# A change to a kernel

A Trainium2 kernel in raw Bass. Each change is traced through the code before it is run; then its result is given, and at the end why.

## The inputs

From the reference program:

~~~python
kernel_name = 'mk_recurrent_d2_jaxref_r8_86a2d3'
~~~

The reference program's inputs, by name, type and shape:

~~~text
L0_attn_x: float32 [8, 512, 128]
L0_attn_ln_w: float32 [4, 128]
L0_attn_ln_b: float32 [4, 128]
L0_attn_log_dt: float32 [4, 128]
L0_attn_A_re_log: float32 [4, 128, 32]
L0_attn_A_im: float32 [4, 128, 32]
L0_attn_C_re: float32 [4, 128, 32]
L0_attn_C_im: float32 [4, 128, 32]
L0_attn_D_skip: float32 [4, 128]
L0_attn_W_out: float32 [4, 256, 128]
L0_attn_b_out: float32 [4, 256]
L0_ffn_weight_fp8: float32 [128, 128]
L0_ffn_bias: float32 [128]
L0_ffn_input_scale: float32 [1]
L0_ffn_weight_scale: float32 [1]
L1_attn_time_decay: float32 [128, 1]
L1_attn_time_first: float32 [128, 1]
L1_attn_time_mix: float32 [1, 1, 128]
L1_attn_Wk: float32 [128, 128]
L1_attn_Wv: float32 [128, 128]
L1_attn_Wr: float32 [128, 128]
L1_attn_Wo: float32 [128, 128]
L1_ffn_gate_w: float32 [8, 128]
L1_ffn_shared_gate: float32 [256, 128]
L1_ffn_shared_up: float32 [256, 128]
L1_ffn_shared_down: float32 [128, 256]
L1_ffn_r_gate: float32 [8, 256, 128]
L1_ffn_r_up: float32 [8, 256, 128]
L1_ffn_r_down: float32 [8, 128, 256]
~~~

## The kernel

This version passes the check below. Parts that the changes do not touch are left out, as marked.

~~~python
from contextlib import ExitStack
import numpy as np
import concourse.bass as bass
from concourse import mybir
P = 128
ARENA = 28944
B, T, H = 8, 512, 128
C = T // P
NL, NM = 4, 32
NSMALL, NBIG = 32, 16
NPOW = NSMALL + NBIG
QH = 16
NQ = H // QH
NK = 3
E, F = 8, 256
# ... lines 16 to 24 left out
CW = 4 * NK * P + T + P
# ... lines 26 to 32 left out
def build(nc, d):
    with ExitStack() as ctx:
# ... lines 35 to 42 left out
        spectra = sb("spectra", [P, NL, C, NK, H])
# ... lines 44 to 53 left out
        w_gate = sb("w_gate", [P, E])
# ... lines 55 to 60 left out
        ker = const[:, 3 * P:6 * P].rearrange("p (k f) -> p k f", k=NK)
        ker2 = const[:, 6 * P:9 * P].rearrange("p (k f) -> p k f", k=NK)
        inv = const[:, 9 * P:12 * P].rearrange("p (k t) -> p k t", k=NK)
        tri = const[:, 12 * P:12 * P + T]
        strict = const[:, 12 * P + T:12 * P + T + P]
        class Carve:
            def __init__(self, at):
                self.at = at
            def __call__(self, *shape):
                n = int(np.prod(shape))
# ... lines 71 to 93 left out
        spectra_flat = spectra[:, :, :, :, :].rearrange("p a b c d -> p (a b c d)")
# ... lines 95 to 114 left out
        acc = cut(2, NK, C * H)
        tmp = cut(NK * H * 6)
        y = cut(2, T)
        th = cut(2, C, H)
        prod = cut(2, C, H)
# ... lines 120 to 124 left out
        th8 = th
        idle = sb("idle", [P, 4])
        assert cut.at <= kgen_end
        tmps, at = [None], 0
        for dist in range(1, C):
            n = (C - dist) * H
            tmps.append(tmp[:, at:at + NK * n].rearrange("p (k n) -> p k n", k=NK))
            at += NK * n
# ... lines 133 to 135 left out
        x1 = x_again
# ... lines 137 to 141 left out
        xT = cut(2, T)
# ... lines 143 to 149 left out
        s_num = cut(T + 1)
        s_den = cut(T + 1)
# ... lines 152 to 172 left out
        oh16 = sb("oh16", [P, C * E], BF16)
        cum16 = sb("cum16", [P, E], BF16)
# ... lines 175 to 182 left out
        strict16 = sb("strict16", [P, P], BF16)
        ones16 = sb("ones16", [P, P], BF16)
# ... lines 185 to 199 left out
        zbank = pb("zbank", [P, NK, T])
        glbank = pb("glbank", [P, 2, T])
        ybank = [pb("ybank0", [P, T]), pb("ybank1", [P, T])]
# ... lines 203 to 247 left out
        z_ready = sem("z_ready")
        conv_step = sem("conv_step")
        far_step = sem("far_step")
        y_psum = sem("y_psum")
        y_ready = sem("y_ready")
        glu_psum = sem("glu_psum")
        glu_tanh = sem("glu_tanh")
        glu_ready = sem("glu_ready")
        h_ready = sem("h_ready")
# ... lines 257 to 262 left out
        x1_step = sem("x1_step")
        nstats = sem("nstats")
# ... lines 265 to 267 left out
        xT_ready = sem("xT_ready")
# ... lines 269 to 273 left out
        logit_psum = sem("logit_psum")
        place_step = sem("place_step")
# ... lines 276 to 290 left out
        masks_ready = sem("masks_ready")
        rank_psum = sem("rank_psum")
# ... lines 293 to 315 left out
        PLACE = 12
        CONV = 6
        block = ctx.enter_context(nc.Block())
        PIECES = [(l, k) for l in range(1, NL) for k in range(NK + 1)]
# ... lines 320 to 328 left out
        def k_par(k):
            return par["u"]
        def run_steps(eng, step):
            for k in range(4):
                par["u"] = k % 2
                step(k)
            with eng.Fori(2, NL * B // 2 - 2) as i:
                for u in range(2):
                    par["u"] = u
                    step(2 * i + u)
            for k in range(NL * B - 4, NL * B + 2):
                par["u"] = k % 2
                step(k)
        def behind(k, back):
            return not isinstance(k, int) or 0 <= k - back < NL * B
        def ahead(k, more):
            return not isinstance(k, int) or k + more < NL * B
        def of(n, t):
            return t[:, n // B] if isinstance(n, int) else t[:, ds(n // B)].squeeze(1)
# ... lines 348 to 355 left out
        def follows(n, ahead):
            return not isinstance(n, int) or n + ahead < B
        def run_tiles(eng, step):
            def at(k, u, rounds):
                step(k, u, lambda back: rounds * 2 + (u - back) // 4)
# ... lines 361 to 367 left out
        def live(k, back):
            return not isinstance(k, int) or 0 <= k - back < NT
        def at_least(n, v):
            return not isinstance(n, int) or n >= v
        @block.sync
        def _(sp):
# ... lines 374 to 387 left out
            sp.dma_start(w_gate[:, :], d["w_gate"]).then_inc(wts_in, 16)
# ... lines 389 to 414 left out
            for b in range(B):
                sp.wait_ge(final_step, b + 1)
                sp.dma_start(d["out"][:, b, :, :], x1[:, b, :, :]).then_inc(out_s, 16)
            sp.wait_ge(out_s, 16 * B)
        @block.gpsimd
        def _(pool):
# ... lines 421 to 444 left out
            for half in range(2):
                cs = slice(half * H // 2, (half + 1) * H // 2)
                for j, (lo, n) in enumerate(((0, NSMALL), (NSMALL, NBIG))):
                    pool.tensor_tensor(decay[:, cs, lo:lo + n],
                                       small[:, 1 + j, cs].unsqueeze(2).broadcast_to([P, H // 2, n]),
                                       iota[:, lo:lo + n].unsqueeze(1).broadcast_to([P, H // 2, n]),
                                       ALU.mult).then_inc(pool_chain, 1)
            def turns_of(q):
# ... lines 453 to 455 left out
                for j, (lo, n) in enumerate(((0, NSMALL), (NSMALL, NBIG))):
                    rate = small[:, 3 + j, QH * q:QH * (q + 1)]
                    pool.tensor_tensor(turns[:, u, :, lo:lo + n],
                                       rate.unsqueeze(2).broadcast_to([P, QH, n]),
                                       iota[:, lo:lo + n].unsqueeze(1).broadcast_to([P, QH, n]),
# ... lines 461 to 464 left out
            for q in range(NQ):
# ... lines 466 to 469 left out
                pool.tensor_tensor(vbd_im[:, q % 2, :, :, :], v_im[:, q % 2, :, :].unsqueeze(2).broadcast_to(shape),
                                   cols[:, 11:11 + NL].unsqueeze(1).unsqueeze(3).broadcast_to(shape),
# ... lines 472 to 499 left out
            def first_residual(n):
                pool.wait_ge(h_ready, B + (NL - 1) * B + n + 1)
                if at_least(n, 1):
                    pool.wait_ge(x1_step, 2 * n)
                else:
                    pool.wait_ge(x_again_in, 16)
                hb, gb, xb = (t[:, n, :, :] if isinstance(n, int) else t[:, ds(n), :, :].squeeze(1) for t in (h, g0, x1))
                sgc = sg.rearrange("p (c h) -> p c h", c=C)
                pool.tensor_tensor(sgc, hb, gb, ALU.mult).then_inc(x1_step, 1)
                pool.wait_ge(x1_step, 2 * n + 1)
                pool.tensor_tensor(xb, xb, sgc, ALU.add).then_inc(x1_step, 1)
            def step(k):
                u = k_par(k)
                if ahead(k, 0):
                    pool.wait_ge(conv_step, CONV * k + 2)
                    two = tmps[2][:, :, H:2 * H]
                    pool.tensor_tensor(two, two, tmps[3], ALU.add).then_inc(far_step, 1)
                if ahead(k, 2):
                    pool.wait_ge(zn_ready, C * (k + 1))
                    rstd(lstats, lrstd, k + 2, u)
                elif k + 2 - NL * B < 2:
                    pool.wait_ge(zn_ready, C * (k + 1))
                    rstd(nstats, nrstd, k + 2 - NL * B, u)
                if behind(k, 2):
                    n = k - 2
                    pool.wait_ge(glu_ready, n + 1)
                    hb = h[:, ds(n % B), :, :].squeeze(1) if not isinstance(n, int) else h[:, n % B, :, :]
                    pool.tensor_tensor(hb, hb, prod[:, u, :, :], ALU.add).then_inc(h_ready, 1)
                if not ahead(k, 4) and ahead(k, 1):
                    first_residual(k - (NL * B - 4))
            for n in range(2):
                rstd(lstats, lrstd, n, n)
            run_steps(pool, step)
            def scaled(n, u):
# ... lines 534 to 541 left out
                pool.tensor_tensor(xs[:, u, :, 0:H], xn1[:, u, :, :],
                                   sc[:, u, 1, :].unsqueeze(2).broadcast_to([P, C, H]), ALU.mult).then_inc(xs_ready, 1)
                pool.tensor_tensor(xs[:, u, :, H], id_f[:, ds(n * C, C)], pconst[:, 6, :], ALU.mult).then_inc(xs_ready, 1)
            def scatter(n, u):
                pool.wait_ge(place_step, PLACE * (n + 1))
# ... lines 547 to 551 left out
            for n in range(B):
                u = n % 2
                if n + 2 < B:
                    rstd(nstats, nrstd, n + 2, u)
# ... lines 556 to 567 left out
            for b in range(B):
                pool.wait_ge(gated, b + 1)
                pool.tensor_tensor(x1[:, b, :, :], x1[:, b, :, :], gat[:, b, :, :], ALU.add).then_inc(final_step, 1)
        @block.scalar
        def _(act):
# ... lines 573 to 584 left out
            def evacuate_taps(q):
                u = q % 2
                bank = (zbank if u == 0 else glbank)[0:NSMALL, 0:2, :]\
# ... lines 588 to 614 left out
            def take_piece(l, k):
                if k < NK:
                    act.wait_ge(spec_psum, NK * l + k + 1)
                    nc.scalar.copy(spectra[:, l, :, k, :], zbank[:, k, :].rearrange("p (d h) -> p d h", d=C))\
                        .then_inc(spec_ready, 1)
                else:
                    act.wait_ge(resp_psum, l + 1)
                    act.activation(resp_high[:, l, :], ybank[1][:, :], ACT.Identity,
# ... lines 623 to 627 left out
            def x_norm_of(n, u):
                act.wait_ge(xrstd, RSTD * (n + 1))
                normalize(h[:, ds(n), :, :].squeeze(1), x_in[:, ds(n), :, :].squeeze(1), u, (x_norm, h_ready))
            def make_zn(n, u):
                act.wait_ge(lrstd, RSTD * (n + 1))
                if not isinstance(n, int) or n >= 2:
                    act.wait_ge(z_ready, n - 1)
                hb = h[:, ds(n % B), :, :].squeeze(1) if not isinstance(n, int) else h[:, n % B, :, :]
                normalize(zn[:, u, :, :], hb, u, (zn_ready, zn_ready))
            def x_part(n, u, more, pieces=((), ())):
# ... lines 638 to 642 left out
                nc.scalar.copy(q8T[:, u, :], ybank[0][:, :]).then_inc(q8T_ready, 1)
# ... lines 644 to 652 left out
            for k in range(NK + 1):
# ... lines 654 to 658 left out
            def norm1(n, u):
# ... lines 660 to 662 left out
                normalize(xn1[:, u, :, :], x1[:, ds(n), :, :].squeeze(1), u, (xn1_ready, xn1_ready))
            def take_turned(n, u):
                act.wait_ge(xn1_turned, n + 1)
                nc.scalar.copy(xT[:, u, :], ybank[0][:, :]).then_inc(xT_ready, 1)
            def step(k):
                u = k_par(k)
                if ahead(k, 1):
                    make_zn(k + 1, 1 - u)
                elif k + 1 - NL * B < 2:
                    norm1(k + 1 - NL * B, 1 - u)
                if behind(k, 1):
                    n = k - 1
                    act.wait_ge(y_psum, n + 1)
                    if not (isinstance(n, int) and n < 2):
                        act.wait_ge(glu_psum, n - 1)
                    act.activation(y[:, 1 - u, :], ybank[1 - u][:, :], ACT.Gelu_apprx_tanh).then_inc(y_ready, 1)
                if behind(k, 2):
                    n = k - 2
                    act.wait_ge(glu_psum, n + 1)
                    if not (isinstance(n, int) and n < 2):
                        act.wait_ge(glu_ready, n - 1)
                    act.activation(th[:, u, :, :],
                                   glbank[:, :, :].rearrange("p a (c o) -> p (a c) o", c=2)[:, :, H:2 * H],
                                   ACT.Tanh, scale=0.5).then_inc(glu_tanh, 1)
                if isinstance(k, int) and k == NL * B:
                    take_turned(0, 0)
            run_steps(act, step)
            def best_tanh(n, u):
                act.wait_ge(place_step, PLACE * n + 2)
                act.activation(sc[:, u, 0, :], mx[:, u, :], ACT.Tanh, scale=0.5).then_inc(mx_tanh, 1)
            def take_outputs(n):
# ... lines 694 to 697 left out
                nc.scalar.copy(sa[:, ds(n), :, :].squeeze(1), ybank[1][:, :].rearrange("p (c h) -> p c h", c=C))\
# ... lines 699 to 701 left out
            def second(n, u):
# ... lines 703 to 708 left out
                act.activation(tr, zbank[:, 2, :], ACT.Tanh, scale=0.5).then_inc(tr_ready, 1)
                def gate_tanh(f):
# ... lines 711 to 713 left out
                    act.activation(tg, glbank[:, 0, :], ACT.Tanh, scale=0.5).then_inc(tg_ready, 1)
# ... lines 715 to 730 left out
            def step(k, u, quarter):
                if live(k, 1):
                    n = k - 1
                    act.wait_ge(gur_psum, n + 1)
                    if at_least(n, 2):
                        act.wait_ge(hr_ready, n - 1)
                    act.activation(sil[:, (u - 1) % 2, :], glbank[:, (u - 1) % 2, 0:F], ACT.Silu).then_inc(sil_ready, 1)
                if live(k, 4):
                    n = k - 4
                    act.wait_ge(y_r_psum, n + 1)
                    if at_least(n, 4):
                        act.wait_ge(stored[u % 4], 16 * quarter(4))
                    nc.scalar.copy(ytok[:, u % 4, :], (xbank[:, 0:P] if u % 2 else zbank[:, 2, 0:P])).then_inc(ytok_ready, 1)
            run_tiles(act, step)
# ... lines 745 to 748 left out
        def _(pe):
            pe.wait_ge(const_in, 32)
            for q in range(NQ):
                u = q % 2
                bank = (zbank if u == 0 else glbank)[0:NSMALL, 0:2, :]\
# ... lines 754 to 759 left out
                for c in range(QH):
                    pe.matmul(bank[:, c, :], pow_re[:, u, c, 0:NSMALL], vbd_re[:, u, c, :, :],
                              start=True, stop=False)
                    mm = pe.matmul(bank[:, c, :], pow_im[:, u, c, 0:NSMALL], vbd_im[:, u, c, :, :],
                                   start=False, stop=True)
                mm.then_inc(taps_psum, 1)
            def piece_of(l, k):
                pe.wait_ge(tapsw_ready, l + 1)
                if k < NK:
                    if l >= 1:
                        pe.wait_ge(spec_ready, NK * (l - 1) + k + 1)
                    pe.matmul(zbank[:, k, :], ker[:, k, :], taps_w[:, l, :, :], start=True, stop=False)
                    pe.matmul(zbank[:, k, H:T], ker2[:, k, :], taps_w[:, l, 0:C - 1, :],
                              start=False, stop=True).then_inc(spec_psum, 1)
                else:
                    if l >= 1:
                        pe.wait_ge(resp_split, l)
                    for c in range(C):
                        mm = pe.matmul(ybank[1][:, c * P:T], taps[:, l, c, :], tri[:, 0:T - c * P],
                                       start=(c == 0), stop=(c == C - 1))
                    mm.then_inc(resp_psum, 1)
            for k in range(NK + 1):
# ... lines 782 to 784 left out
            def x_part(n, u, past, pieces=((), ())):
# ... lines 786 to 788 left out
                for c in range(C):
                    mm = pe.transpose(ybank[0][:, c * P:(c + 1) * P], q8r[:, u, c * P:(c + 1) * P], ident[:, :])
                mm.then_inc(q8_turned, 1)
                for piece in pieces[0]:
                    piece_of(*piece)
                pe.wait_ge(q8T_ready, n + 1)
                if past:
                    pe.wait_ge(g0_ready, n)
                pe.matmul(xbank[:, :], ones3[:, :], b_ffn.unsqueeze(1).broadcast_to([3, C, H]), start=True, stop=False)
                for c in range(C):
                    mm = pe.matmul(xbank[:, c * H:(c + 1) * H], q8T[:, u, c * P:(c + 1) * P], w8[:, :],
                                   start=False, stop=(c == C - 1))
                mm.then_inc(ffn_psum, 1)
                for piece in pieces[1]:
                    piece_of(*piece)
            for n in range(B):
                x_part(n, n % 2, n > 0, pieces_at(n))
            def turn(n, u):
                pe.wait_ge(xn1_ready, C * (n + 1))
                if at_least(n, 1):
                    pe.wait_ge(place_step, PLACE * n - 4)
                for c in range(C):
                    mm = pe.transpose(ybank[0][:, c * P:(c + 1) * P], xn1[:, u, c, :], ident[:, :])
                mm.then_inc(xn1_turned, 1)
            def kvr(n):
                pe.wait_ge(xm_step, 2 * (n + 1))
                if at_least(n, 1):
                    pe.wait_ge(wkv_step, WKV * (n - 1) + 1)
                    pe.wait_ge(tr_ready, n)
# ... lines 818 to 823 stand in the diff
                u = k_par(k)
                if ahead(k, 0):
                    pe.wait_ge(zn_ready, C * (k + 1))
                    if not (isinstance(k, int) and k < 1):
                        pe.wait_ge(conv_step, CONV * k - 2)
                    for m in range(NK):
                        mm = pe.matmul(zbank[:, m, :], fwd[m], zn[:, u, :, :], start=True, stop=True)
                    mm.then_inc(z_ready, 1)
                if behind(k, 1):
                    n = k - 1
                    pe.wait_ge(conv_step, CONV * (n + 1))
                    if behind(n, 2):
                        pe.wait_ge(y_ready, n - 1)
                    pe.matmul(ybank[1 - u][:, :], ident_r[:, :], of(n, resp_high), start=True, stop=False)
                    pe.matmul(ybank[1 - u][:, :], ident_r[:, :], of(n, resp_low), start=False, stop=False)
                    for c in range(C):
                        for m in range(NK):
                            mm = pe.matmul(ybank[1 - u][:, c * P:(c + 1) * P], acc[:, 1 - u, m, c * H:(c + 1) * H],
                                           inv[:, m, :], start=False, stop=(c == C - 1 and m == NK - 1))
                    mm.then_inc(y_psum, 1)
# ... lines 844 to 850 stand in the diff
                    dyn = not isinstance(n, int)
                    wg = w_glu[:, ds(n // B), :].squeeze(1) if dyn else w_glu[:, n // B, :]
                    bg = b_glu[:, ds(n // B), :].broadcast_to([3, 2, 2 * H]) if dyn \
                        else b_glu[:, n // B:n // B + 1, :].broadcast_to([3, 2, 2 * H])
                    for a in range(2):
                        pe.matmul(glbank[:, a, :], ones3[:, :], bg, start=True, stop=False)
                        for c in range(2):
                            mm = pe.matmul(glbank[:, a, c * 2 * H:(c + 1) * 2 * H],
                                           y[:, u, (2 * a + c) * P:(2 * a + c + 1) * P], wg,
                                           start=False, stop=(c == 1))
                    mm.then_inc(glu_psum, 1)
                if isinstance(k, int) and k == NL * B:
# ... lines 863 to 874 stand in the diff
                    pe.wait_ge(fo_ready, n)
                for c in range(C):
                    for f in range(2):
                        mm = pe.matmul(xbank[:, c * H:(c + 1) * H], hs[:, u, f, c * P:(c + 1) * P], w_sd[:, f, :],
                                       start=(f == 0), stop=(f == 1))
                mm.then_inc(down_psum, 1)
                pe.wait_ge(rw_ready, n + 1)
                if at_least(n, 1):
                    pe.wait_ge(sa_ready, n)
                for c in range(C):
# ... lines 885 to 902 stand in the diff
                    if f or at_least(n, 1):
                        pe.wait_ge(ffn_step, 2 * (2 * n + f))
                    for m in range(2):
                        mm = pe.matmul(glbank[:, m, :], w_sgu[:, m, f * P:(f + 1) * P], xT[:, u, :],
                                       start=True, stop=True)
                    mm.then_inc(gu_psum, 1)
                gate_up(0)
                if follows(n, 1):
                    logits(n + 1, 1 - u)
                if at_least(n, 1):
                    outputs(n - 1, 1 - u)
                if follows(n, 1):
                    ranks(n + 1)
                gate_up(1)
                if follows(n, 1):
                    kvr(n + 1)
                if follows(n, 2):
                    turn(n + 2, u)
            run_batches(pe, second)
            outputs(B - 1, 1)
            pe.wait_ge(place_step, PLACE * B)
            pe.matmul(ybank[0][:, 0:E], ones16[:, :], cum16[:, :], start=True, stop=True).then_inc(rank_psum, 1)
            pe.wait_ge(tables_ready, 3)
            pe.wait_ge(routed_in, 16)
            pe.wait_ge(fo_ready, B)
            pe.wait_ge(sa_ready, B)
            loaded = {}
            def step(k, u, quarter):
                def expert(back):
                    if u - back not in loaded:
                        loaded[u - back] = pe.value_load(tile_e[0:1, ds(k - back)], min_val=0, max_val=E - 1)
                    return loaded[u - back]
                if u == 0:
                    loaded.clear()
                e_up = expert(1) if live(k, 1) else None
                e_down = expert(4) if live(k, 4) else None
                if live(k, 0):
                    pe.wait_ge(tiles_in[u % 4], 16 * (quarter(0) + 1))
                    if at_least(k, 2):
                        pe.wait_ge(tile_copied, k - 1)
                    pe.transpose(zbank[:, u % 2, 0:P], xtok[:, u % 4, 0:H], ident[:, :]).then_inc(tile_turned, 1)
                if live(k, 4):
                    n, e = k - 4, e_down
                    pe.wait_ge(hT_ready, n + 1)
                    if at_least(n, 2):
                        pe.wait_ge(ytok_ready, n - 1)
                    out = xbank[:, 0:P] if u % 2 else zbank[:, 2, 0:P]
                    for f in range(2):
                        mm = pe.matmul(out, hT_r[:, u % 2, f * P:(f + 1) * P],
                                       routed[:, ds(e * (2 * H) + E * 2 * F + f * H, H)], start=(f == 0), stop=(f == 1))
                    mm.then_inc(y_r_psum, 1)
                if live(k, 3):
                    n, v = k - 3, (u - 3) % 2
                    pe.wait_ge(hr_ready, n + 1)
                    if at_least(n, 2):
                        pe.wait_ge(hT_ready, n - 1)
                    for f in range(2):
                        mm = pe.transpose(ybank[v][:, f * P:(f + 1) * P], h_r[:, v, f * P:(f + 1) * P], ident[:, :])
                    mm.then_inc(hr_turned, 1)
                if live(k, 1):
                    n, v, e = k - 1, (u - 1) % 2, e_up
                    pe.wait_ge(tile_copied, n + 1)
                    if at_least(n, 2):
                        pe.wait_ge(hr_ready, n - 1)
                    pe.matmul(glbank[:, v, :], xt_r[:, v, :], routed[:, ds(e * (2 * F), 2 * F)],
                              start=True, stop=True).then_inc(gur_psum, 1)
            run_tiles(pe, step)
        @block.vector
        def _(dve):
            links = [0]
            def link(ins):
                links[0] += 1
                ins.then_inc(dve_chain, 1)
                dve.wait_ge(dve_chain, links[0])
            def tt(o, a, b, op):
                link(dve.tensor_tensor(o, a, b, op))
            def ts(o, a, s1, s2, op0, op1=None):
                link(dve.tensor_scalar(o, a, s1, s2, op0) if op1 is None
                     else dve.tensor_scalar(o, a, s1, s2, op0, op1))
            def stt(o, a, s, b, op0, op1):
                link(dve.scalar_tensor_tensor(out=o, in0=a, scalar=s, in1=b, op0=op0, op1=op1))
# ... lines 984 to 1026 left out
            link(dve.reciprocal(S[15], S[15]))
# ... lines 1028 to 1058 left out
            for q in range(NQ):
# ... lines 1060 to 1069 left out
                def coef(x):
                    return x[:, QH * q:QH * (q + 1)].unsqueeze(2).broadcast_to([P, QH, NBIG])
# ... lines 1072 to 1089 left out
            link(dve.reciprocal(idle[:, 2:3], cols[:, 9:10]))
            w16 = [bsp16[:, i, 0:NBIAS] for i in range(3)]
            link(dve.tensor_copy(w16[0], biases_raw))
            tt(bsp[:, 0, :], biases_raw, w16[0], ALU.subtract)
            link(dve.tensor_copy(w16[1], bsp[:, 0, :]))
            tt(bsp[:, 1, :], bsp[:, 0, :], w16[1], ALU.subtract)
            link(dve.tensor_copy(w16[2], bsp[:, 1, :]))
# ... lines 1097 to 1103 left out
            for l in range(NL):
                dve.tensor_tensor(taps_w[:, l, :, :], taps[:, l, :, :],
                                  ln_w_rows[:, l, :].unsqueeze(1).broadcast_to([P, C, H]),
# ... lines 1107 to 1109 left out
            def norm_stats(src, u, done):
                for c in range(C):
                    dve.bn_stats(stats[:, u, c, :], src[:, c, :]).then_inc(done, 1)
            def quantize(n, u, past):
# ... lines 1114 to 1117 left out
                dve.wait_ge(h_ready, n + 1)
# ... lines 1119 to 1136 left out
            def layer_stats(n, u):
                if not isinstance(n, int) or n >= 2:
                    dve.wait_ge(lrstd, RSTD * (n - 1))
                dve.wait_ge(h_ready, n + 1)
                hb = h[:, ds(n % B), :, :].squeeze(1) if not isinstance(n, int) else h[:, n % B, :, :]
                norm_stats(hb, u, lstats)
            def split_response(l):
                dve.wait_ge(resp_ready, l + 1)
                dve.scalar_tensor_tensor(out=resp_low[:, l, :], in0=ybank[1][:, :], scalar=cols[:, l:l + 1],
                                         in1=resp_high[:, l, :].bitcast(F32), op0=ALU.mult,
                                         op1=ALU.subtract).then_inc(resp_split, 1)
            def x_part(n, u, more, past):
                quantize(n, u, past)
                if more:
                    norm_stats(x_in[:, ds(n + 2), :, :].squeeze(1), u, xstats)
                else:
                    layer_stats(n - (B - 2), u)
                if past:
                    gate0(n - 1, 1 - u)
            dve.wait_ge(x_in_s, 16)
            for u in range(2):
                norm_stats(x_in[:, u, :, :], u, xstats)
            for n in range(B):
                x_part(n, n % 2, n + 2 < B, n > 0)
                if n % 2 == 0:
                    split_response(n // 2)
            gate0(B - 1, 1)
            dve.tensor_scalar(w_attn[:, 3, :], w_attn[:, 3, :], 0.5, None, ALU.mult).then_inc(w_half, 1)
            dve.tensor_scalar(w_sd[:, :, :], w_sd[:, :, :], 0.5, None, ALU.mult).then_inc(w_half, 1)
            ts(dcol[:, 3:4], cols[:, 4:5], -1.0, 1.0, ALU.mult, ALU.add)
            dve.wait_ge(dcols, 3)
            def mix(n, u):
                dve.wait_ge(xT_ready, n + 1)
                dve.tensor_scalar(xm, xT[:, u, :], cols[:, 4:5], None, ALU.mult).then_inc(xm_step, 1)
# ... lines 1171 to 1220 stand in the diff
                l8 = ybank[0][:, 0:C * E].rearrange("p (c e) -> p c e", c=C)
                rank = ybank[0][:, C * E:2 * C * E].rearrange("p (c e) -> p c e", c=C)
                oh = oh16[:, :].rearrange("p (c e) -> p c e", c=C)
                dve.wait_ge(logit_psum, n + 1)
                dve.tensor_copy(lt[:, :, :], l8).then_inc(place_step, 1)
                yield
                dve.wait_ge(place_step, w + 1)
                dve.tensor_reduce(mx[:, u, :], lt[:, :, :], AX, ALU.max).then_inc(place_step, 1)
                yield
                dve.wait_ge(place_step, w + 2)
                dve.tensor_tensor(pick[:, :, :], lt[:, :, :], mx[:, u, :].unsqueeze(2).broadcast_to(cE),
                                  ALU.is_ge).then_inc(place_step, 1)
                yield
                dve.wait_ge(place_step, w + 3)
                dve.scalar_tensor_tensor(out=pick[:, :, :], in0=pick[:, :, :], scalar=-float(E),
                                         in1=iota_e[:, :].unsqueeze(1).broadcast_to(cE),
                                         op0=ALU.mult, op1=ALU.add).then_inc(place_step, 1)
                yield
                dve.wait_ge(place_step, w + 4)
                dve.tensor_reduce(emin[:, :], pick[:, :, :], AX, ALU.min).then_inc(place_step, 1)
                yield
                dve.wait_ge(place_step, w + 5)
                dve.tensor_tensor(oh, pick[:, :, :], emin[:, :].unsqueeze(2).broadcast_to(cE),
                                  ALU.is_equal).then_inc(place_step, 1)
                yield
                dve.wait_ge(place_step, w + 6)
                dve.tensor_reduce(count[:, :], oh.rearrange("p c e -> p e c"), AX, ALU.add).then_inc(place_step, 1)
                yield
                dve.wait_ge(rank_psum, n + 1)
                dve.wait_ge(place_step, w + 7)
                dve.tensor_tensor(place[:, :, :], rank, region[:, :].unsqueeze(1).broadcast_to(cE),
                                  ALU.add).then_inc(place_step, 1)
                yield
                dve.tensor_tensor(cum16[:, :], cum16[:, :], count[:, :], ALU.add).then_inc(place_step, 1)
                yield
                dve.wait_ge(place_step, w + 8)
                dve.tensor_tensor(place[:, :, :], place[:, :, :], oh, ALU.mult).then_inc(place_step, 1)
                yield
                dve.wait_ge(place_step, w + 10)
                dve.tensor_reduce(slot_f[:, :], place[:, :, :], AX, ALU.add).then_inc(place_step, 1)
                yield
                dve.wait_ge(place_step, w + 11)
                if at_least(n, 2):
                    dve.wait_ge(scattered[u], 16 * C * (n // 2))
                dve.tensor_copy(slot[:, u, :], slot_f[:, :]).then_inc(place_step, 1)
                yield
            dve.memset(cum16[:, :], 0.0).then_inc(masks_ready, 1)
            dve.tensor_copy(strict16[:, :], strict).then_inc(masks_ready, 1)
# ... lines 1269 to 1276 stand in the diff
                if at_least(n, 1):
                    dve.wait_ge(ek_ready, n)
                dve.tensor_scalar(kmin, zbank[:, 0, :], 60.0, None, ALU.min).then_inc(kmin_ready, 1)
                if follows(n, 1):
                    mix(n + 1, 1 - u)
                next(routing, None)
                if follows(n, 2):
                    dve.wait_ge(x1_step, 2 * (n + 3))
                    norm_stats(x1[:, ds(n + 2), :, :].squeeze(1), u, nstats)
                next(routing, None)
                w = WKV * n
                if at_least(n, 1):
                    dve.wait_ge(wkv_step, w)
                dve.wait_ge(ek_ready, n + 1)
                dve.tensor_tensor(kv, ek, zbank[:, 1, :], ALU.mult).then_inc(wkv_step, 1)
                next(routing, None)
                step_decay = dcol[:, 1:2].broadcast_to([P, T])
                dve.tensor_tensor_scan(s_den[:, 1:T + 1], step_decay, ek, 0.0, ALU.mult, ALU.add).then_inc(wkv_step, 1)
                next(routing, None)
                dve.wait_ge(wkv_step, w + 1)
                dve.tensor_tensor_scan(s_num[:, 1:T + 1], step_decay, kv, 0.0, ALU.mult, ALU.add).then_inc(wkv_step, 1)
                next(routing, None)
                def shared(f):
                    dve.wait_ge(tg_ready, 2 * n + f + 1)
                    dve.scalar_tensor_tensor(out=sl, in0=tg, scalar=1.0, in1=glbank[:, 0, :], op0=ALU.add,
# ... lines 1302 to 1304 left out
                    dve.tensor_tensor(hs[:, u, f, :], sl, glbank[:, 1, :], ALU.mult).then_inc(ffn_step, 1)
# ... lines 1306 to 1310 left out
                dve.scalar_tensor_tensor(out=den, in0=ek, scalar=dcol[:, 2:3], in1=s_den[:, 0:T], op0=ALU.mult,
                                         op1=ALU.add).then_inc(wkv_step, 1)
                dve.wait_ge(wkv_step, w + 3)
                dve.scalar_tensor_tensor(out=num, in0=kv, scalar=dcol[:, 2:3], in1=s_num[:, 0:T], op0=ALU.mult,
# ... lines 1315 to 1323 left out
                for _ in routing:
                    pass
# ... lines 1326 to 1331 left out
            dve.wait_ge(rank_psum, B + 1)
            link(dve.tensor_copy(total, ybank[0][:, 0:E]))
# ... lines 1334 to 1337 left out
            link(dve.tensor_tensor_scan(ends, ones_e[:, :], tiles, 0.0, ALU.mult, ALU.add))
            past, their = tile_tmp[:, 0, :, :], tile_tmp[:, 1, :, :]
            tE = [P, NT, E]
            tt(past, iota_t[:, :].unsqueeze(2).broadcast_to(tE), ends.unsqueeze(1).broadcast_to(tE), ALU.is_ge)
            link(dve.tensor_reduce(tile_n[:, :], past, AX, ALU.add))
            tt(their, past, tiles.unsqueeze(1).broadcast_to(tE), ALU.mult)
            link(dve.tensor_reduce(tile_s[:, :], their, AX, ALU.add))
# ... lines 1345 to 1351 left out
            def step(k, u, quarter):
                if live(k, 0):
                    dve.wait_ge(tile_turned, k + 1)
                    if at_least(k, 2):
                        dve.wait_ge(gur_psum, k - 1)
                    dve.tensor_copy(xt_r[:, u % 2, :], zbank[:, u % 2, 0:P]).then_inc(tile_copied, 1)
                    if at_least(k, 8):
                        dve.wait_ge(stored[u % 4], 16 * quarter(4))
                    row = xtok[:, u % 4, H:XROW]
                    dve.scalar_tensor_tensor(out=shift[:, u:u + 1], in0=row, scalar=float(B * T), in1=own_rows[:, ds(k)],
                                             op0=ALU.is_ge, op1=ALU.mult).then_inc(ids_ready, 1)
                    dve.wait_ge(ids_ready, 2 * k + 1)
                    dve.tensor_tensor(ids[:, u:u + 1], row, shift[:, u:u + 1], ALU.add).then_inc(ids_ready, 1)
                if live(k, 3):
                    n, v = k - 3, (u - 3) % 2
                    dve.wait_ge(hr_turned, n + 1)
                    if at_least(n, 2):
                        dve.wait_ge(y_r_psum, n - 1)
                    dve.tensor_copy(hT_r[:, v, :], ybank[v][:, 0:2 * P]).then_inc(hT_ready, 1)
                if live(k, 1):
                    n, v = k - 1, (u - 1) % 2
                    dve.wait_ge(sil_ready, n + 1)
                    if at_least(n, 2):
                        dve.wait_ge(hr_turned, n - 1)
                    dve.tensor_tensor(h_r[:, v, :], sil[:, v, :], glbank[:, v, F:2 * F],
                                      ALU.mult).then_inc(hr_ready, 1)
            run_tiles(dve, step)
# ... lines 1379 to 1403 left out
def laid_out(x):
# ... lines 1405 to 1407 left out
    col = lambda a: np.broadcast_to(a.reshape(-1, 1), (P, 1))
    half_pi = np.full((P, 1), np.pi / 2, np.float32)
    zero = np.zeros((P, 1), np.float32)
    return {
# ... lines 1412 to 1427 left out
        "w_gate": f(x["L1_ffn_gate_w"].T),
# ... lines 1429 to 1445 left out
~~~

## The check

Each version is built for the chip and then run in the instruction-level simulator with its race detector on. The run must end, and the outputs must be finite and agree with the reference within bounds. A version can fail by a data race, a semaphore race, a deadlock, NaN or inf, wrong values, a read of memory that it has not written, or a refusal by the build. The simulator fills memory that was never written with NaN and refuses most reads of bytes that still belong to an earlier tile. The race detector takes semaphore waits and drains, with what follows from them, as order. Queue order serves between TensorE's matmuls and transposes, except in the row-tile case below; on another engine it does not order a compute instruction's write after an earlier compute instruction's read, whatever the distance. It also counts as data races, when nothing orders them, two engines on one PSUM bank and 32-partition quadrant, reads included; two matmuls from different row tiles of one tiling mode into one bank and quadrant; and two Pool instructions in which different Q7 cores both read or both write the same 16 partitions, the cores being counted from each operand's start partition. A wait on an engine's compute instruction covers its earlier compute instructions. Most reads of SBUF or PSUM bytes last written under another tensor's name are refused, padding included.

## Change 1, to the kernel above

~~~diff
--- before.py
+++ after.py
@@ -818,6 +818,20 @@
                 for m in range(3):
                     mm = pe.matmul(zbank[:, m, :], w_attn[:, m, :], xm, start=True, stop=True)
                 mm.then_inc(kvr_psum, 1)
+            def logits(n, u):
+                pe.wait_ge(xT_ready, n + 1)
+                for c in range(C):
+                    mm = pe.matmul(ybank[0][:, c * E:(c + 1) * E], xT[:, u, c * P:(c + 1) * P], w_gate[:, :],
+                                   start=True, stop=True)
+                mm.then_inc(logit_psum, 1)
+            def ranks(n):
+                pe.wait_ge(place_step, PLACE * n + 6)
+                rank = ybank[0][:, C * E:2 * C * E]
+                pe.matmul(rank, strict16[:, :], oh16[:, :], start=True, stop=False)
+                for c in range(1, C):
+                    pe.matmul(rank[:, c * E:], ones16[:, :], oh16[:, 0:(C - c) * E], start=False, stop=False)
+                pe.matmul(rank, ones16[:, :], cum16[:, :].unsqueeze(1).broadcast_to([P, C, E]),
+                          start=False, stop=True).then_inc(rank_psum, 1)
             pe.wait_ge(ident_ready, 1)
             pe.wait_ge(resp_split, NL)
             def step(k):
@@ -844,7 +858,10 @@
                 if behind(k, 2):
                     n = k - 2
                     if isinstance(k, int) and k == NL * B + 1:
+                        logits(0, 0)
                         kvr(0)
+                        pe.wait_ge(masks_ready, 3)
+                        ranks(0)
                     pe.wait_ge(y_ready, n + 1)
                     if not (isinstance(n, int) and n < 1):
                         pe.wait_ge(glu_ready, n)
@@ -863,12 +880,6 @@
                     pe.wait_ge(y_ready, k - 1)
                     turn(0, 0)
             run_steps(pe, step)
-            def logits(n, u):
-                pe.wait_ge(xT_ready, n + 1)
-                for c in range(C):
-                    mm = pe.matmul(ybank[0][:, c * E:(c + 1) * E], xT[:, u, c * P:(c + 1) * P], w_gate[:, :],
-                                   start=True, stop=True)
-                mm.then_inc(logit_psum, 1)
             def outputs(n, u):
                 pe.wait_ge(ffn_step, 2 * (2 * n + 2))
                 if at_least(n, 1):
@@ -885,18 +896,7 @@
                     mm = pe.matmul(ybank[1][:, c * H:(c + 1) * H], rw[:, u, c * P:(c + 1) * P], w_attn[:, 3, :],
                                    start=True, stop=True)
                 mm.then_inc(attn_psum, 1)
-            def ranks(n):
-                pe.wait_ge(place_step, PLACE * n + 6)
-                rank = ybank[0][:, C * E:2 * C * E]
-                pe.matmul(rank, strict16[:, :], oh16[:, :], start=True, stop=False)
-                for c in range(1, C):
-                    pe.matmul(rank[:, c * E:], ones16[:, :], oh16[:, 0:(C - c) * E], start=False, stop=False)
-                pe.matmul(rank, ones16[:, :], cum16[:, :].unsqueeze(1).broadcast_to([P, C, E]),
-                          start=False, stop=True).then_inc(rank_psum, 1)
             pe.wait_ge(w_half, 2)
-            logits(0, 0)
-            pe.wait_ge(masks_ready, 3)
-            ranks(0)
             turn(1, 1)
             def second(n, u):
                 def gate_up(f):
@@ -1171,50 +1171,6 @@
                 dve.wait_ge(xm_step, 2 * n + 1)
                 dve.scalar_tensor_tensor(out=xm[:, 1:T], in0=xT[:, u, 0:T - 1], scalar=dcol[:, 3:4],
                                          in1=xm[:, 1:T], op0=ALU.mult, op1=ALU.add).then_inc(xm_step, 1)
-            layer_stats(2, 0)
-            def step(k):
-                u = k_par(k)
-                if ahead(k, 0):
-                    w = CONV * k
-                    dve.wait_ge(z_ready, k + 1)
-                    if behind(k, 2):
-                        dve.wait_ge(y_psum, k - 1)
-                    if behind(k, 1):
-                        dve.wait_ge(conv_step, w)
-                    for dist in range(C - 1, -1, -1):
-                        n = C - dist
-                        sp_d = of(k, spectra)[:, dist, :, :]
-                        dst = acc[:, u, :, :] if dist == 0 else tmps[dist]
-                        dve.tensor_tensor(dst.rearrange("p k (c h) -> p k c h", c=n),
-                                          zbank[:, :, 0:n * H].rearrange("p k (c h) -> p k c h", c=n),
-                                          sp_d.unsqueeze(2).broadcast_to([P, NK, n, H]),
-                                          ALU.mult).then_inc(conv_step, 1)
-                    for dist in range(1, C - 1):
-                        dve.wait_ge(conv_step, w + C - 1 + dist)
-                        if dist == C - 2:
-                            dve.wait_ge(far_step, k + 1)
-                        a = acc[:, u, :, dist * H:]
-                        dve.tensor_tensor(a, a, tmps[dist], ALU.add).then_inc(conv_step, 1)
-                if behind(k, 2):
-                    n = k - 2
-                    if isinstance(k, int) and k == NL * B + 1:
-                        mix(0, 0)
-                    dve.wait_ge(glu_tanh, n + 1)
-                    if behind(n, 2):
-                        dve.wait_ge(h_ready, B + n - 1)
-                    dve.scalar_tensor_tensor(
-                        out=prod[:, u, :, :], in0=th[:, u, :, :], scalar=1.0,
-                        in1=glbank[:, :, :].rearrange("p a (c o) -> p (a c) o", c=2)[:, :, 0:H],
-                        op0=ALU.add, op1=ALU.mult).then_inc(glu_ready, 1)
-                if ahead(k, 3):
-                    layer_stats(k + 3, 1 - u)
-                elif k + 3 - NL * B < 2:
-                    n = k + 3 - NL * B
-                    dve.wait_ge(x1_step, 2 * (n + 1))
-                    norm_stats(x1[:, n, :, :], n % 2, nstats)
-            run_steps(dve, step)
-            link(dve.memset(s_num[:, 0:1], 0.0))
-            link(dve.memset(s_den[:, 0:1], 0.0))
             def place_tokens(n, u):
                 w = PLACE * n
                 cE = [P, C, E]
@@ -1269,8 +1225,52 @@
             dve.memset(ones16[:, :], 1.0).then_inc(masks_ready, 1)
             dve.wait_ge(pool_consts, 8)
             dve.wait_ge(masks_ready, 3)
-            for _ in place_tokens(0, 0):
-                pass
+            layer_stats(2, 0)
+            def step(k):
+                u = k_par(k)
+                if ahead(k, 0):
+                    w = CONV * k
+                    dve.wait_ge(z_ready, k + 1)
+                    if behind(k, 2):
+                        dve.wait_ge(y_psum, k - 1)
+                    if behind(k, 1):
+                        dve.wait_ge(conv_step, w)
+                    for dist in range(C - 1, -1, -1):
+                        n = C - dist
+                        sp_d = of(k, spectra)[:, dist, :, :]
+                        dst = acc[:, u, :, :] if dist == 0 else tmps[dist]
+                        dve.tensor_tensor(dst.rearrange("p k (c h) -> p k c h", c=n),
+                                          zbank[:, :, 0:n * H].rearrange("p k (c h) -> p k c h", c=n),
+                                          sp_d.unsqueeze(2).broadcast_to([P, NK, n, H]),
+                                          ALU.mult).then_inc(conv_step, 1)
+                    for dist in range(1, C - 1):
+                        dve.wait_ge(conv_step, w + C - 1 + dist)
+                        if dist == C - 2:
+                            dve.wait_ge(far_step, k + 1)
+                        a = acc[:, u, :, dist * H:]
+                        dve.tensor_tensor(a, a, tmps[dist], ALU.add).then_inc(conv_step, 1)
+                if behind(k, 2):
+                    n = k - 2
+                    if isinstance(k, int) and k == NL * B + 1:
+                        mix(0, 0)
+                        for _ in place_tokens(0, 0):
+                            pass
+                    dve.wait_ge(glu_tanh, n + 1)
+                    if behind(n, 2):
+                        dve.wait_ge(h_ready, B + n - 1)
+                    dve.scalar_tensor_tensor(
+                        out=prod[:, u, :, :], in0=th[:, u, :, :], scalar=1.0,
+                        in1=glbank[:, :, :].rearrange("p a (c o) -> p (a c) o", c=2)[:, :, 0:H],
+                        op0=ALU.add, op1=ALU.mult).then_inc(glu_ready, 1)
+                if ahead(k, 3):
+                    layer_stats(k + 3, 1 - u)
+                elif k + 3 - NL * B < 2:
+                    n = k + 3 - NL * B
+                    dve.wait_ge(x1_step, 2 * (n + 1))
+                    norm_stats(x1[:, n, :, :], n % 2, nstats)
+            run_steps(dve, step)
+            link(dve.memset(s_num[:, 0:1], 0.0))
+            link(dve.memset(s_den[:, 0:1], 0.0))
             def second(n, u):
                 routing = place_tokens(n + 1, 1 - u) if follows(n, 1) else iter(())
                 dve.wait_ge(kvr_psum, n + 1)
~~~

### Trace

1. Hunks in order.
 - PE: `logits` and `ranks` are defined before the steps. They touch ybank[0] columns 0:32 and 32:64, xT, w_gate, strict16, ones16, oh16, cum16, `xT_ready`, `logit_psum`, `place_step`, `rank_psum`.
 - PE step 33: `logits(0, 0)` goes before `kvr(0)`; `masks_ready` and `ranks(0)` go after it.
 - PE: the old definitions and the three old calls after `w_half` go.
 - DVE: the conv step moves below `place_tokens`, the mask writes, and the `pool_consts` and `masks_ready` waits.
 - DVE step 33: `place_tokens(0, 0)` runs after `mix(0, 0)`; the old call after the memsets goes.

2. Does the earlier `dve.wait_ge(pool_consts, 8)` close a cycle? Pool's steps need `conv_step`, so its increments must precede Pool's `run_steps`. The increments are in left-out lines. Printed code has `def scaled` directly after `run_steps(pool, step)`, and the Pool gaps outside later helpers and loops lie ahead of it, among the setup. Before its steps Pool prints `rstd(lstats, lrstd, n, n)` for n = 0, 1, fed by DVE's `x_part` at n = 6, 7, earlier than the new wait. `layer_stats(2, 0)` now follows the wait, and its consumer is in Pool's step 0. No printed line forms a cycle.

3. Step 33 across engines: k = 33, u = 1, n = 31. PE's `logits(0, 0)` waits `xT_ready` 1. ScalarE gives it in step 32 through `take_turned(0, 0)`, which needs PE's `turn(0, 0)`, also in step 32. DVE's `mix(0, 0)` needs the same `xT_ready` and brings `xm_step` to 2. PE then does `kvr(0)`. DVE waits `logit_psum` 1, already issued, and runs to `place_step` 7. It stops at `rank_psum` 1. PE's `ranks(0)` wants `place_step` 6 and `masks_ready` 3, both met, so rank is posted and DVE reaches `place_step` 12.

4. After that PE wants `y_ready` 32 and `glu_ready` 31. The former comes from ScalarE's step 32 and the latter from DVE's step 32 (n = 30). DVE's `glu_tanh` 32 then follows PE's `glu_psum` 32. Pool's step 33 only needs `glu_ready` 32. Every wait is served by an earlier program point; no deadlock.

5. Is ybank[0] free for logits? The y of n = 30 used ybank[0] in step 31; PE's step 32 waited `y_ready` 31 before `turn(0, 0)`. The transpose result was read by the copy that posts `xT_ready`, and `logits` waits for it. ScalarE's GELU of n = 31 reads ybank[1], another bank. Closed.

6. Do logits and ranks collide in one bank? `ranks` waits `place_step` 6, which covers the `l8` read at 1. DVE reads rank only after `rank_psum`. Each start=True clears written-bits, not data, as the Trainium skill's PSUM page states, and no open group is left in this bank. `turn(1, 1)` waits 12 - 4 = 8, the count of the rank-reading add. Closed.

7. Is w_gate landed, now that logits precedes `w_half`? DVE's `w_half` scalings come before the convolution. PE's step 32 waited `conv_step` 6·32 = 192, a later DVE instruction, so everything the `w_half` wait covered on DVE is already covered. Closed without the hidden DMA wait.

8. Operands of `ranks`: strict16, ones16 and cum16 are separate `sb` tensors written before DVE's steps under `masks_ready`; oh16 is written at increment 6. cum16 is rewritten only after DVE waits `rank_psum` 1, so after PE's read. The bf16 pairs are those used before.

9. Could lt, pick or place share arena bytes with th or prod, still live at step 33? Their allocations are left out; oh16 and cum16 nearby are separate tensors. xT and xm were already live beside th at this point. Overlap of the small buffers cannot be shown from the printed lines.

10. Counts: place tile 0 makes 12 increments once; `w = PLACE * n` for tile 1 starts at 12. `slot` for n = 0 needs no `scattered` wait, and `best_tanh` waits 2 as a minimum, so its sc write is unaffected. DVE's read chain inside `place_tokens` keeps its own waits.

11. The riskiest access is logits writing ybank[0] inside step 33, closed by `pe.wait_ge(xT_ready, n + 1)`; the hidden placement of the small buffers is the remaining doubt. The forecast is a pass.

Verdict before the run: it passes the check (chance of passing: 84 in 100).

### Result

The version failed with a data race.

~~~text
PsumBankConflict: PSUM bank conflict (core 0): Activation READ(glbank) and the earlier PE WRITE(glbank) both use PSUM bank 3, partitions 0-31, and nothing orders them: the earlier instruction is PE instruction #1125 and engine Activation is only synchronized with PE instructions through #1120.
Prior Instruction I-3647 :  PE Matmult out=[dt.float32@glbank_set:[[1024, 128], [1, 512]]] in=[dt.float32@arena_set+23296:[[28944, 128], [1, 512]], dt.float32@w_sgu_set:[[512, 128], [1, 128]]] start_tensor_calc=True stop_tensor_calc=True tile_size=(128, 128) tile_position=(0, 0) 
Current Instruction I-2331 : ACT Activation wait:S[glu_ready]>=30 out=[dt.float32@arena_set+20224:[[28944, 128], [1, 512]]] in=[dt.float32@glbank_set+128:[[1024, 128], [256, 4], [1, 128]], 0, 0.5, 0] func=ActivationFunctionType.Tanh  update:S[glu_tanh]++1
~~~

## Trying a fix

The ACT read is the `glbank` Tanh of step 33: its `glu_ready` wait of 30 is `n - 1` for n = 31. ACT's `glu_psum` wait of 32 covers PE through #1120. The four transposes of `turn(1, 1)` are #1121 to #1124, so #1125 is the first matmul of `gate_up(0)` in tile 0, reading `w_sgu` and `xT`. That call skips its `ffn_step` wait. Formerly `ranks(0)` stood after the steps and needed `place_step` 6, which DVE posted only after its last `glu_ready`. Moving `place_tokens(0, 0)` ahead of that product removed the order; `turn(1, 1)` now gets `place_step` 8 too early. PE must wait until both ACT and DVE have read `glbank`. `glu_ready` 32 proves both; a wait after `w_half` keeps the early routing.

~~~diff
--- before.py
+++ after.py
@@ -898,4 +898,5 @@
                 mm.then_inc(attn_psum, 1)
             pe.wait_ge(w_half, 2)
+            pe.wait_ge(glu_ready, NL * B)
             turn(1, 1)
             def second(n, u):
~~~

DVE's increment 32 of `glu_ready` follows its own `glbank` read and its wait for `glu_tanh` 32, so both readers finish before `gate_up(0)` writes. No cycle arises: PE has already issued `glu_psum` 32 and `ranks(0)`, and before them all else that the product needs from PE. The count ends at 32. The remaining risk is an arena overlap between small routing buffers and `th` or `prod`, whose placement is left out; a pass is likely. Chance of passing: 87 in 100.

The patched version passed the check.

The run confirms that `glu_ready` 32 supplies the missing order for `gate_up(0)` and that the doubted overlap of the routing buffers brought no failure; the patched version was not run on a chip. The patch cures the fault and keeps the early routing. It orders slightly more than the fault needs: `turn(1, 1)`, which writes ybank[0], now also waits for `prod`. A wait placed after that call was not tried.

## Why change 1 failed

The rule that decides the case is stated by the check and the message: two engines on one PSUM bank and quadrant need an order, reads included. Before the change, the `place_step` wait in `ranks(0)` kept the writes of `gate_up(0)` behind both readers without naming glbank, and so did the wait for 8 in `turn(1, 1)`. The Trainium skill's PSUM page says hardware does not arbitrate such a collision and that readers mostly get wrong data, so a chip would be exposed to harm too (not run).

The trace in hindsight. Step 1 listed that the old calls after `pe.wait_ge(w_half, 2)` go, but no step asked what the wait in `ranks(0)` there had ordered, and none visited the first `gate_up(0)`. Step 7 examined the `w_half` neighbourhood only for w_gate and the DVE scalings. Step 6 used the wait of `turn(1, 1)` for 8 only to clear ybank[0], without noticing that the same count no longer proves DVE's step 33 finished. Step 4 followed glbank's semaphores through `glu_tanh` 32 for deadlock but never asked which next PE write to glbank waits on them. Step 11 accordingly named a ybank[0] access as the riskiest, and its forecast of a pass was false.

The deadlock and ybank[0] checks in steps 3 to 6 agree with the code, and the message names no fault there. The doubt of step 9 about the small buffers was not the fault: the patched version passed with their placement unchanged.

To carry over. When instructions that post a semaphore move ahead of others on their engine, list every later access that the waits on it used to order after those others, in memory the moved call never touches as well, and find what orders each one now.
